# A change to a kernel

A Trainium2 kernel in Tile. Each change is traced through the code before it is run; then its result is given, and at the end why.

## The inputs

From the reference program:

~~~python
kernel_name = 'mk_conv_seq_d2_conv_nchw192_45ec43'
~~~

The reference program's inputs, by name, type and shape:

~~~text
x: float32 [8, 192, 64, 64]
L0_conv_W_in: float32 [384, 192]
L0_conv_W_dw: float32 [384, 1, 3, 3]
L0_conv_b_dw: float32 [384]
L0_conv_W_xd: float32 [16, 384]
L0_conv_W_w: float32 [4608, 16]
L0_conv_W_l: float32 [1536, 16]
L0_conv_W_u: float32 [1536, 16]
L0_conv_W_d: float32 [1536, 16]
L0_conv_w_m: float32 [4]
L0_conv_grn_gamma: float32 [384]
L0_conv_grn_beta: float32 [384]
L0_conv_ln_w: float32 [384]
L0_conv_ln_b: float32 [384]
L0_conv_W_out: float32 [192, 384]
L1_conv_norm1_g: float32 [192]
L1_conv_norm1_b: float32 [192]
L1_conv_qkv_w: float32 [576, 192]
L1_conv_qkv_b: float32 [576]
L1_conv_proj_w: float32 [192, 192]
L1_conv_proj_b: float32 [192]
L1_conv_rpb_table: float32 [225, 6]
L1_conv_temperature: float32 [6, 1, 1]
L1_conv_norm2_g: float32 [192]
L1_conv_norm2_b: float32 [192]
L1_conv_fc1_w: float32 [768, 192]
L1_conv_fc1_b: float32 [768]
L1_conv_fc2_w: float32 [192, 768]
L1_conv_fc2_b: float32 [192]
~~~

## The kernel

This version passes the check below. Parts that the changes do not touch are left out, as marked.

~~~python
import heapq
from contextlib import ExitStack
import numpy as np
import concourse.bass as bass
import concourse.tile as tile
from concourse import mybir
from concourse._compat import with_exitstack
from concourse.masks import make_identity
F32 = mybir.dt.float32
U8 = mybir.dt.uint8
AF = mybir.ActivationFunctionType
ALU = mybir.AluOpType
AX = mybir.AxisListType
PSUM = bass.MemoryType.PSUM
DRAM = bass.MemoryType.DRAM
P = 128
B, DM, H, W = 8, 192, 64, 64
DIN, ND, NS = 384, 4, 16
CT = DIN // P
CH = 8
HEADS, HD, WS = 6, 32, 8
HALF = DM // 2
NG = H // WS
GT = WS * W
NT = GT // P
FF = 4 * DM
NM = FF // P
NR = 3 * NT * 2
RG = 32
NEG = -100.0
LN_EXP = "natural_log_exp_and_others"
def view(ap, dims, offset=0):
    return bass.AP(ap.tensor, ap.offset + offset, [ap.ap[0]] + dims)
class Held:
    def __init__(self, pool, shape, name, bufs=None, tag=None, dtype=F32):
        self.args = pool, shape, dtype, name, tag or name, bufs or pool.bufs
        self.tag, self.bufs = (id(pool), tag or name), bufs or pool.bufs
        self.users, self.left, self.end, self.tile = [], 0, 0.0, None
    def make(self):
        pool, shape, dtype, name, tag, bufs = self.args
        self.tile = pool.tile(shape, dtype, name=name, tag=tag, bufs=bufs)
    def __call__(self):
        return self.tile
class Step:
    def __init__(self, engine, fn, cost, rank, lane, n):
        self.engine, self.fn, self.cost, self.rank, self.lane, self.n = engine, fn, cost, rank, lane, n
        self.before, self.after, self.makes, self.held = 0, [], [], []
        self.ready = self.start = self.end = 0.0
class Plan:
    HOP = 70.0
    TICK, ENTRY = 10240 / 3, 3060.0
    SLACK = 100.0
    def __init__(self):
        self.steps, self.writers, self.readers = [], {}, {}
        self.parts = {}
        self.rank, self.lane = 0.0, 0
# ... lines 57 to 90 left out
        s.before = len(deps)
# ... lines 92 to 94 left out
    def _index(self, items):
        for item in items:
            h = item[0] if isinstance(item, tuple) else item
            self.parts.setdefault(h, set()).add(item)
    def _overlaps(self, item, table):
        h = item[0] if isinstance(item, tuple) else item
        for k in self.parts.get(h, ()):
            if k in table and (k == item or not isinstance(k, tuple) or not isinstance(item, tuple)):
                yield k
# ... lines 104 to 107 left out
        def clock(k):
            if k not in full:
                full[k] = counted.get(k - 1, 0.0) >= self.ENTRY
            return 2.4 if full[k] else 1.2
        def stream(t, cycles, share):
            while cycles > 1e-6:
                k = int(t / self.TICK)
                rate = clock(k)
                m = min(cycles, ((k + 1) * self.TICK - t) * rate + 1e-3)
                counted[k] = counted.get(k, 0.0) + m * share
                cycles -= m
                t += m / rate
            return t
# ... lines 121 to 125 left out
        def startable(s):
            t, need = s.ready, {}
            for h in s.makes:
                q = queues[h.tag, s.lane]
                if q[first[h.tag, s.lane]] is not s:
                    return None
                need[h.tag] = need.get(h.tag, 0) + 1
            for tag, n in need.items():
                if len(slots[tag]) < n:
                    return None
                t = max(t, sorted(slots[tag])[n - 1])
            return t
# ... lines 138 to 196 left out
def tile_ss2d_then_window_attention(ctx: ExitStack, tc: tile.TileContext, a: dict, out: bass.AP):
    nc = tc.nc
    x = a["x"]
    const = ctx.enter_context(tc.tile_pool(name="const", bufs=1))
    queues = [nc.sync, nc.scalar]
    n_loads = 0
    def load(name, src=None, rows=None):
        nonlocal n_loads
        src = a[name] if src is None else src
        shape = list(src.shape)
        t = const.tile([rows or shape[0]] + shape[1:], F32, tag=name, name=name)
        if rows:
            nc.vector.memset(t[HALF:rows], 0.0)
        queues[n_loads % 2].dma_start(t[0 : shape[0]], src)
        n_loads += 1
        return t
    def blank(name, shape, value=None):
        t = const.tile(shape, F32, tag=name, name=name)
        if value is not None:
            nc.vector.memset(t, value)
        return t
    w_in = load("w_in", rows=P)
    vecs = load("vecs")
    w_xd = load("w_xd")
    w_g1 = load("w_g1")
    w_g2 = load("w_g2")
    w_m = load("w_m", a["w_m"].partition_broadcast(P))
    w_out = load("w_out")
    w_qk = load("w_qk", rows=P)
    w_v = load("w_v", rows=P)
    b_v = load("b_v")
    w_pr = load("w_pr", rows=P)
    n1_g = load("n1_g", a["n1_g"].partition_broadcast(P))
    n_cols = load("n_cols")
    temp = load("temp", a["temp"].partition_broadcast(P))
    rpb = load("rpb")
    w_f1 = load("w_f1", rows=P)
    w_f2 = load("w_f2")
    b_f2 = load("b_f2")
    b_dw, gamma, beta, ln_w, ln_b = (vecs[:, k, :] for k in range(5))
    n1_b, n2_g, n2_b = (n_cols[:, k, :] for k in range(3))
    ident = blank("ident", [P, P])
    make_identity(nc, ident)
    ones = blank("ones", [P, P], 1.0)
    mean384 = blank("mean384", [P, P], 1.0 / DIN)
    eps5 = blank("eps5", [P, 1], 1e-5)
    eps7 = blank("eps7", [P, 1], 1e-7)
    neg = blank("neg", [P, 64], NEG)
    hid = [[blank(f"hid{d}_{ct}", [P, (H + 2) * CH], 0.0) for ct in range(CT)] for d in range(ND)]
    xin = [blank(f"xin{k}", [P, WS, W + 2], 0.0) for k in range(2)]
    w_cv = blank("w_cv", [P, CT, 4, 3, RG], 0.0)
    strip = blank("strip", [P, 4, 4 * (W + 2)], 0.0)
    xt = blank("xt", [P, 2, 8, W], 0.0)
    sT, oT, xT = (blank(n, [P, 2, GT], 0.0) for n in ("sT", "oT", "xT"))
    for t in (sT, oT, xT):
        nc.vector.memset(t[HALF : HALF + 1, 1, :], 1.0)
    dram = ctx.enter_context(tc.tile_pool(name="dram", bufs=2, space=DRAM))
    pad = [dram.tile([DIN, H + 2, W + 2], F32, name=f"pad{k}", bufs=1) for k in range(2)]
    for k in range(2):
        for row in (0, H + 1):
            nc.sync.dma_start(
                pad[k][:, row, :].rearrange("(n p) w -> p n w", p=P), hid[0][0][:, 0 : CT * (W + 2)].rearrange("p (n w) -> p n w", n=CT)
            )
    with tc.tile_pool(name="prep", bufs=2) as prep, tc.tile_pool(name="prep_ps", bufs=2, space=PSUM) as prep_ps:
        w_dw = prep.tile([3 * RG, CT * 4 * 3], F32, name="w_dw")
        nc.sync.dma_start(w_dw, a["w_dw"])
        id3 = prep.tile([3 * RG, RG], F32, name="id3")
        nc.vector.tensor_add(id3, ident[0 : 3 * RG, 0:RG], ident[0 : 3 * RG, RG : 2 * RG])
        nc.vector.tensor_add(id3, id3, ident[0 : 3 * RG, 2 * RG : 3 * RG])
        nc.vector.tensor_mul(
# ... lines 267 to 273 left out
        wsum = prep.tile([P, CT], F32, name="wsum")
        nc.vector.tensor_reduce(wsum, w_out, AX.X, ALU.add, negate=True)
        nc.vector.tensor_scalar(wsum, wsum, 1.0 / DM, None, ALU.mult)
        for ct in range(CT):
            nc.vector.tensor_scalar(w_out[:, ct, :], w_out[:, ct, :], wsum[:, ct : ct + 1], None, ALU.add)
        def bias_row(name, dst, products, *more):
            n = dst.shape[-1]
            row = prep.tile([1, n], F32, name="row_" + name)
            nc.sync.dma_start(row, a[name])
            for at in range(0, n, 384):
                m = min(384, n - at)
                ps = prep_ps.tile([P, 512], F32, name="ps_pre")
                for k, (lhsT, rhs) in enumerate(products):
                    nc.tensor.matmul(
                        ps[0:1, 0:m], lhsT=lhsT, rhs=rhs[:, at : at + m], start=k == 0, stop=k == len(products) - 1
                    )
                nc.vector.tensor_add(row[:, at : at + m], row[:, at : at + m], ps[0:1, 0:m])
            for extra in more:
                got = prep.tile([1, n], F32, name="more_" + name)
                nc.sync.dma_start(got, a[extra])
                nc.vector.tensor_add(row, row, got)
            nc.sync.dma_start(dst[HALF : HALF + 1, 1, :], row)
        bias_row("b_qk", w_qk, [(n1_b[:, ci : ci + 1], w_qk[0:HALF, ci, :]) for ci in range(2)])
        for j in range(2):
            ps = prep_ps.tile([P, 512], F32, name="ps_pre")
            for ci in range(2):
                nc.tensor.matmul(
                    ps[0:HALF, 0:1],
                    lhsT=w_v[0:HALF, ci, j * HALF : (j + 1) * HALF],
                    rhs=n1_b[:, ci : ci + 1],
                    start=ci == 0,
                    stop=ci == 1,
                )
            nc.vector.tensor_add(b_v[:, j : j + 1], b_v[:, j : j + 1], ps[0:HALF, 0:1])
        bias_row("b_pr", w_pr, [(b_v[:, j : j + 1], w_pr[0:HALF, j, :]) for j in range(2)], "n1_br")
        bias_row("b_f1", w_f1, [(n2_b[:, ci : ci + 1], w_f1[0:HALF, ci, :]) for ci in range(2)])
        for ci in range(2):
            w = w_f1[0:HALF, ci, :]
            nc.vector.tensor_scalar(w, w, n2_g[:, ci : ci + 1], None, ALU.mult)
        top_b = prep.tile([P, 3], F32, name="top_b")
        nc.vector.tensor_reduce(top_b, rpb, AX.X, ALU.max)
        nc.vector.tensor_sub(rpb, rpb, top_b.unsqueeze(2).to_broadcast([P, 3, 64]))
    spool = ctx.enter_context(tc.tile_pool(name="scan", bufs=2))
    fpool = ctx.enter_context(tc.tile_pool(name="front", bufs=1))
    lpool = ctx.enter_context(tc.tile_pool(name="rows", bufs=3))
    small = ctx.enter_context(tc.tile_pool(name="small", bufs=2))
    g_ps = ctx.enter_context(tc.tile_pool(name="g_ps", bufs=1, space=PSUM))
    n_ps = ctx.enter_context(tc.tile_pool(name="n_ps", bufs=2, space=PSUM))
    u_ps = ctx.enter_context(tc.tile_pool(name="u_ps", bufs=2, space=PSUM))
    l_ps = ctx.enter_context(tc.tile_pool(name="l_ps", bufs=2, space=PSUM))
    nc.scalar.preload_act_table_set(LN_EXP)
    plan = Plan()
# ... lines 326 to 328 left out
    mm = lambda slots, n, share=1.0: (slots * n * 4.0, share)
    dma = lambda n=1: (350.0 * n, 2600.0)
    tiny = (150.0, 90.0)
    def bank(name="lp"):
        return Held(l_ps, [P, 512], name, tag="lp")
    def rsqrt(v, key, shape, name, gain=1.0):
        r = Held(small, shape, name + "_r")
        plan("ACT", tiny, lambda: nc.scalar.activation(r(), v(), AF.Ln), r=[key], w=[r])
        plan("ACT", tiny, lambda: nc.scalar.activation(r(), r(), AF.Exp, scale=-0.5), w=[r])
        def newton():
            nc.gpsimd.tensor_mul(v(), v(), r())
            nc.gpsimd.tensor_mul(v(), v(), r())
            nc.gpsimd.tensor_scalar(v(), v(), -0.5 * gain, 1.5 * gain, ALU.mult, ALU.add)
            nc.gpsimd.tensor_mul(v(), v(), r())
        plan("POOL", (900.0, 60.0), newton, r=[r], w=[key])
    def front(b, xs, xsT):
        xb = x[b].rearrange("(k p) h w -> p k h w", p=HALF)
        padded = pad[b % 2]
        def project(ct, s):
# ... lines 348 to 355 left out
            pin = bank()
            def products():
                out = pin().rearrange("p (h w) -> p h w", h=8)
                for k in range(2):
                    nc.tensor.matmul(
                        out, lhsT=w_in[:, k, ct * P : (ct + 1) * P], rhs=xt[:, k], start=k == 0, stop=k == 1
                    )
# ... lines 363 to 370 left out
            plan(
                "SP",
                dma(),
                lambda: nc.sync.dma_start(own[:, 8 * s + 1 : 8 * s + 9, :], cur),
                r=[("xin", s % 2)],
                w=[("pad", b % 2, ct, s)],
            )
        def convolve(ct, s):
            own = padded[ct * P : (ct + 1) * P]
            pc = bank()
            rows4 = strip.rearrange("p q (h w) -> p q h w", h=4)
            for k in range(2):
                def read(row=8 * s + 4 * k):
                    for dy in range(3):
                        nc.sync.dma_start(
                            strip[dy * RG : (dy + 1) * RG],
                            own[:, row + dy : row + dy + 4, :].rearrange("(q m) h w -> m q (h w)", m=RG),
                        )
                near = [("pad", b % 2, ct, n) for n in range(max(0, s + k - 1), min(NG, s + k + 1))]
                plan("SP", dma(3), read, r=near, w=["strip"])
                def products(k=k):
                    for dx in range(3):
                        for q in range(4):
                            nc.tensor.matmul(
                                pc()[q * RG : (q + 1) * RG, k * 256 : (k + 1) * 256].rearrange("p (h w) -> p h w", h=4),
                                lhsT=w_cv[:, ct, q, dx, :],
                                rhs=rows4[:, q, :, dx : dx + W],
                                start=dx == 0,
                                stop=dx == 2,
                            )
                plan("PE", mm(3, 256), products, r=["strip"], w=[(pc, k)])
            rows = slice(s * 64, (s + 1) * 64)
            st = Held(fpool, [P, CH, 64], "st")
            plan(
                "ACT",
                (650.0, 150.0),
                lambda: nc.scalar.activation(
                    st().rearrange("p t (i c) -> p i c t", c=CH),
                    pc().rearrange("p (i c t) -> p i c t", c=CH, t=CH),
                    AF.Identity,
                    bias=b_dw[:, ct : ct + 1],
                ),
                r=[pc],
                w=[st],
            )
            sn = Held(fpool, [P, 8, W], "sn")
            plan(
                "ACT",
                act(512),
                lambda: nc.scalar.activation(
                    sn(), pc().rearrange("p (h w) -> p h w", h=8), AF.Identity, bias=b_dw[:, ct : ct + 1]
                ),
                r=[pc],
                w=[sn],
            )
            plan("SP", dma(), lambda: nc.sync.dma_start(xs()[:, ct, :, rows], st()), r=[st], w=[(xs, ct, s)])
            plan("SP", dma(), lambda: nc.sync.dma_start(xsT()[:, ct, :, rows], sn()), r=[sn], w=[(xsT, ct, s)])
        for ct in range(CT):
            for s in range(NG + 1):
# ... lines 430 to 433 left out
                yield
    def scan(b, xs, xsT, z, made):
        gx = Held(small, [P, CT, CH], "gx")
        def by(ap, d):
            return ap.rearrange("p (i c) -> p i c", c=CH) if d % 2 == 0 else ap.rearrange("p (c i) -> p c i", c=CH)
        def state(d, ct, row=1):
            s = hid[d][ct]
            return view(s, [[1, 512]], row * CH) if d % 2 == 0 else view(s, [[H + 2, CH], [1, H]], row)
        def like(ap, d):
            return ap if d % 2 == 0 else by(ap, d)
        def proxy(t):
            x0 = Held(spool, [P, CT, 512], "x0", bufs=1)
            plan("SP", dma(), lambda: nc.sync.dma_start(x0(), xs()[:, :, t, :]), r=[xs], w=[x0])
            px = bank()
            def products():
                for ct in range(CT):
                    nc.tensor.matmul(px(), lhsT=w_xd[:, ct, :], rhs=x0()[:, ct, :], start=ct == 0, stop=ct == CT - 1)
# ... lines 451 to 462 left out
            return x0, xe, xo
        def project(dst, w, row, n, col, xp):
            rows = slice(row, row + n)
            nc.tensor.matmul(dst, lhsT=w[rows, col : col + P], rhs=xp[rows, :], start=True, stop=True)
        def tile_of(t, d, ct, xp, x0, y3, last):
# ... lines 468 to 482 left out
            def xv():
                v = by(flat(), d)
                return v[:, :, ::-1] if d == 2 else v[:, ::-1, :] if d == 3 else v
# ... lines 486 to 489 left out
                def start():
                    now = by(view(hid[d][ct], [[1, 512]], CH), d) if d % 2 == 0 else state(d, ct)
                    nc.vector.tensor_mul(now, by(pl(), d), xv())
                plan("DVE", vec(512), start, r=[pl, xd], w=[h_key])
            else:
                g = Held(g_ps, [P, 2, 512], "g")
                nb = Held(n_ps, [P, 512], "nb")
                def gates():
                    project(pl(), w_g1, 96, RG, ch, xp())
                    for r in range(2):
                        project(g()[:, r, :], w_g1, RG * r, RG, ch, xp())
                    project(nb(), w_g1, 64, RG, ch, xp())
# ... lines 502 to 508 left out
                plan("ACT", act(1024), lambda: nc.scalar.activation(ab(), g(), AF.Abs), r=[g], w=[ab])
                def by_state(dst, src, row, n):
                    if d % 2 == 0:
                        nc.vector.tensor_mul(dst, src, view(hid[d][ct], [[CH, n], [1, 512]], row * CH))
                    else:
                        nc.vector.tensor_mul(
                            dst.rearrange("p r (c i) -> p r c i", c=CH),
                            src.rearrange("p r (c i) -> p r c i", c=CH),
                            view(hid[d][ct], [[1, n], [H + 2, CH], [1, H]], row),
                        )
# ... lines 519 to 572 left out
                def both():
                    project(pd(), w_g2, 0, 64, ch, xp())
                    project(pu(), w_g2, 64, 64, ch, xp())
# ... lines 576 to 592 left out
                def onto():
                    y = by(yt(), 0)
                    if d == 2:
                        nc.gpsimd.tensor_add(y, y, by(dx(), 0))
                    else:
                        nc.gpsimd.tensor_add(y, y, dx().rearrange("p (c i) -> p i c", c=CH))
# ... lines 599 to 602 left out
            def means():
                for ct in range(CT):
                    nc.tensor.matmul(pm(), lhsT=mean384, rhs=y3()[:, ct, :], start=ct == 0, stop=ct == CT - 1)
# ... lines 606 to 616 left out
            def variances():
                for tt in range(NT):
                    for ct in range(CT):
                        nc.tensor.matmul(
                            pv()[:, tt : tt + 1],
                            lhsT=sq()[:, ct, tt * P : (tt + 1) * P],
                            rhs=mean384[:, 0:1],
                            start=ct == 0,
                            stop=ct == CT - 1,
                        )
# ... lines 627 to 693 left out
        def total():
            nc.vector.tensor_reduce(gn(), gx(), AX.X, ALU.add)
            nc.vector.tensor_scalar(gn(), gn(), 1e-18, None, ALU.max)
            nc.vector.tensor_copy(gr(), gn())
# ... lines 698 to 701 left out
        def mean_g():
            for ct in range(CT):
                nc.tensor.matmul(
                    pg()[:, 0:1], lhsT=mean384, rhs=gn()[:, ct : ct + 1], start=ct == 0, stop=ct == CT - 1
                )
        plan("PE", mm(3, 128), mean_g, r=[gn], w=[pg])
        sc, bb, rd = Held(small, [P, CT], "sc"), Held(small, [P, CT], "bb"), Held(small, [P, 1], "rd")
        wz = Held(small, [P, CT, DM], "wz")
        def weights():
            nc.vector.tensor_scalar(rd(), pg()[:, 0:1], 1e-6, None, ALU.add)
            nc.vector.reciprocal(rd(), rd())
            nc.vector.tensor_scalar(sc(), gn(), rd(), None, ALU.mult)
            nc.vector.tensor_mul(sc(), sc(), gamma)
            nc.vector.tensor_scalar(sc(), sc(), 1.0, None, ALU.add)
            nc.vector.tensor_mul(bb(), sc(), ln_b)
            nc.vector.tensor_add(bb(), bb(), beta)
            nc.vector.tensor_mul(sc(), sc(), ln_w)
            for ct in range(CT):
                nc.vector.tensor_scalar(wz()[:, ct, :], w_out[:, ct, :], sc()[:, ct : ct + 1], None, ALU.mult)
        plan("DVE", (2000.0, 80.0), weights, r=[pg, gn], w=[rd, sc, bb, wz])
        pb = bank()
        def bias():
            for ct in range(CT):
                nc.tensor.matmul(
                    pb()[0:1, 0:DM], lhsT=bb()[:, ct : ct + 1], rhs=w_out[:, ct, :], start=ct == 0, stop=ct == CT - 1
                )
        plan("PE", mm(3, DM), bias, r=[bb], w=[pb])
        bz = Held(small, [1, DM], "bz")
        plan("ACT", act(DM), lambda: nc.scalar.copy(bz(), pb()[0:1, 0:DM]), r=[pb], w=[bz])
        made[b] = wz, bz
        yield
    def window_row(b, g, z, wz, bz):
        def two_blocks(dst, key, src):
            for ci in range(2):
                pt = bank()
                def turn(ci=ci, pt=pt):
                    for tt in range(NT):
                        nc.tensor.transpose(
                            pt()[0:HALF, tt * P : (tt + 1) * P], src()[:, tt, ci * HALF : (ci + 1) * HALF], ident
                        )
                plan("PE", mm(4, P, 0.75), turn, r=[src], w=[pt])
                plan(
                    "ACT",
                    act(512),
                    lambda ci=ci, pt=pt: nc.scalar.copy(dst[0:HALF, ci, :], pt()[0:HALF, :]),
                    r=[pt],
                    w=[(key, ci)],
                )
        zg = Held(lpool, [P, CT, CH, 64], "six", bufs=2)
        plan("SP", dma(), lambda: nc.sync.dma_start(zg(), z()[:, :, :, g * 64 : (g + 1) * 64]), r=[z], w=[zg])
        s0 = Held(lpool, [P, NT, DM], "s0", bufs=2)
        junk = Held(lpool, [P, DM], "junk", bufs=1)
        for t2 in range(2):
            pz = bank()
            ss = Held(small, [P, 2], "ss")
            for k in range(2):
                def tokens(t2=t2, k=k, pz=pz):
                    tt = 2 * t2 + k
                    for ct in range(CT + 1):
                        for w in range(2):
                            half = pz()[64 * w : 64 * w + 64, k * DM : (k + 1) * DM]
                            if ct < CT:
                                tok = view(zg(), [[CH, 64]], ct * 512 + 2 * tt + w)
                                nc.tensor.matmul(half, lhsT=tok, rhs=wz()[:, ct, :], start=ct == 0, stop=False)
                            else:
                                nc.tensor.matmul(half, lhsT=ones[0:1, 0:64], rhs=bz(), start=False, stop=True)
                plan("PE", mm(4, DM, 0.8), tokens, r=[zg, wz, bz], w=[(pz, k)])
                plan(
                    "ACT",
                    (330.0, 195.0),
                    lambda k=k, pz=pz, ss=ss: nc.scalar.activation(
                        junk(), pz()[:, k * DM : (k + 1) * DM], AF.Square, accum_out=ss()[:, k : k + 1]
                    ),
                    r=[(pz, k)],
                    w=[junk, (ss, k)],
                )
# ... lines 778 to 783 left out
            rsqrt(ss, ss, [P, 2], "ss")
            def scaled(t2=t2, pz=pz, ss=ss):
                for k in range(2):
                    nc.vector.scalar_tensor_tensor(
                        s0()[:, 2 * t2 + k, :],
                        pz()[:, k * DM : (k + 1) * DM],
                        ss()[:, k : k + 1],
                        n1_g,
                        ALU.mult,
                        ALU.mult,
                    )
# ... lines 795 to 800 left out
        for tt in range(NT):
            pq = bank()
            def projected(tt=tt, pq=pq):
                tok = slice(tt * P, (tt + 1) * P)
                for ci in range(2):
                    nc.tensor.matmul(
                        pq()[:, 0:DIN], lhsT=sT[:, ci, tok], rhs=w_qk[:, ci, :], start=ci == 0, stop=ci == 1
                    )
# ... lines 809 to 836 left out
            def values(p2=p2, pv=pv):
                for k in range(2):
                    tok = slice((2 * p2 + k) * P, (2 * p2 + k + 1) * P)
                    for ci in range(2):
                        nc.tensor.matmul(
                            pv()[:, k * DM : (k + 1) * DM],
                            lhsT=sT[:, ci, tok],
                            rhs=w_v[:, ci, :],
                            start=ci == 0,
                            stop=ci == 1,
                        )
# ... lines 848 to 870 left out
        def unit():
            qk_h = qk().rearrange("p t (h d) -> p (t h) d", d=HD)
            nc.vector.tensor_mul(
                qk_h, qk_h, nn().rearrange("p t h -> p (t h)").unsqueeze(2).to_broadcast([P, NT * 12, HD])
            )
# ... lines 876 to 878 left out
        for k in range(4):
            pt = bank()
            def turn(k=k, pt=pt):
                for tt in range(NT):
                    nc.tensor.transpose(
                        pt()[0:HALF, tt * P : (tt + 1) * P], qk()[:, tt, k * HALF : (k + 1) * HALF], ident
                    )
# ... lines 886 to 894 left out
        at = Held(lpool, [P, NR, 64], "six", bufs=2)
        top, kth = (Held(small, [P, NR, 8], n, bufs=1) for n in ("top", "kth"))
        rd = Held(small, [P, NR], "rden")
        for r in range(3):
            pa = bank()
            rng = slice(r * WS, (r + 1) * WS)
            def scores(r=r, pa=pa):
                rows = slice(32 * r, 32 * r + 32)
                for w in range(WS):
                    tok = slice(w * 64, w * 64 + 64)
                    for j in range(2):
                        nc.tensor.matmul(
                            pa()[64 * j : 64 * j + 64, tok],
                            lhsT=qkT[0]()[rows, j, tok],
                            rhs=qkT[1]()[rows, j, tok],
                            start=True,
                            stop=True,
                        )
# ... lines 913 to 920 left out
            for i0 in range(r * WS, (r + 1) * WS, 4):
                def largest(i0=i0):
                    four = range(i0, i0 + 4)
                    rest = [small.tile([P, 64], F32, name="rest", bufs=4) for _ in four]
                    for i in four:
                        nc.vector.max(top()[:, i, :], at()[:, i, :])
                    for i in four:
                        nc.vector.match_replace(rest[i - i0], top()[:, i, :], at()[:, i, :], -3.0e38)
                    for i in four:
                        nc.vector.max(kth()[:, i, :], rest[i - i0])
# ... lines 931 to 935 left out
            def mask(rng=rng, less=less):
                nc.vector.tensor_tensor(
                    less(), at()[:, rng, :], kth()[:, rng, 7:].to_broadcast([P, WS, 64]), ALU.is_lt
                )
                nc.vector.copy_predicated(
                    at()[:, rng, :], less(), neg.unsqueeze(1).to_broadcast([P, WS, 64])
                )
# ... lines 943 to 962 left out
            def denominators(part=part, rng=rng):
                nc.vector.tensor_reduce(rd()[:, rng], part(), AX.X, ALU.add)
                nc.vector.reciprocal(rd()[:, rng], rd()[:, rng])
# ... lines 966 to 977 left out
        for r in range(3):
            pt = bank()
            def turn(r=r, pt=pt):
                for p in range(NT):
                    i = r * WS + 2 * p
                    nc.tensor.transpose(
                        pt()[:, p * P : (p + 1) * P], at()[:, i : i + 2, :].rearrange("p w m -> p (w m)"), ident
                    )
# ... lines 986 to 995 left out
        def attend():
            for p in range(NT):
                for j in range(2):
                    for r in range(3):
                        for w in range(2):
                            nc.tensor.matmul(
                                po[w]()[32 * r : 32 * r + 32, (j * NT + p) * 64 : (j * NT + p + 1) * 64],
                                lhsT=v()[64 * w : 64 * w + 64, p, j * HALF + 32 * r : j * HALF + 32 * r + 32],
                                rhs=aT()[64 * w : 64 * w + 64, r, p, 64 * j : 64 * j + 64],
                                start=True,
                                stop=True,
                            )
# ... lines 1008 to 1020 left out
        plan.lane = 3
        x2, xn = (Held(lpool, [P, NT, DM], n, bufs=1) for n in ("x2", "xn"))
        for t2 in range(2):
# ... lines 1024 to 1026 left out
            def projected(t2=t2, pp=pp):
                for k in range(2):
                    tok = slice((2 * t2 + k) * P, (2 * t2 + k + 1) * P)
                    for j in range(2):
                        nc.tensor.matmul(
                            pp()[:, k * DM : (k + 1) * DM],
                            lhsT=oT[:, j, tok],
                            rhs=w_pr[:, j, :],
                            start=j == 0,
                            stop=j == 1,
                        )
# ... lines 1038 to 1049 left out
            def moments(t2=t2, stats=stats, mv=mv):
                for k in range(2):
                    nc.vector.bn_stats(stats()[:, k, :], x2()[:, 2 * t2 + k, :])
                    nc.vector.bn_aggr(mv()[:, k, :], stats()[:, k, :])
# ... lines 1054 to 1062 left out
            def normed(t2=t2, mv=mv, sd=sd):
                for k in range(2):
                    tt = 2 * t2 + k
                    nc.vector.tensor_scalar(
                        xn()[:, tt, :], x2()[:, tt, :], mv()[:, k, 0:1], sd()[:, k : k + 1], ALU.subtract, ALU.mult
                    )
            plan("DVE", (600.0, 90.0), normed, r=[(x2, t2), mv, sd], w=[(xn, t2)])
            yield
        two_blocks(xT, "xT", xn)
        yield
        for hf in range(2):
            hd = Held(lpool, [P, NM, 256], "hd", bufs=1)
            for m2 in range(NM // 2):
                ph = bank()
                def widened(hf=hf, m2=m2, ph=ph):
                    tok = slice(hf * 256, hf * 256 + 256)
                    for k in range(2):
                        cols = slice((2 * m2 + k) * P, (2 * m2 + k + 1) * P)
                        for ci in range(2):
                            nc.tensor.matmul(
                                ph()[:, k * 256 : (k + 1) * 256],
                                lhsT=w_f1[:, ci, cols],
                                rhs=xT[:, ci, tok],
                                start=ci == 0,
                                stop=ci == 1,
                            )
                plan("PE", mm(4, 256), widened, r=["xT"], w=[ph])
                plan(
                    "ACT",
                    act(512),
                    lambda hd=hd, m2=m2, ph=ph: nc.scalar.copy(
                        hd()[:, 2 * m2 : 2 * m2 + 2, :].rearrange("p k n -> p (k n)"), ph()
                    ),
                    r=[ph],
                    w=[(hd, m2)],
                )
                yield
            def gelu(hd=hd):
                nc.scalar.activation(hd(), hd(), AF.Gelu)
                nc.scalar.preload_act_table_set(LN_EXP)
            plan("ACT", (4000.0, 120.0), gelu, w=[hd])
            yield
            pf = bank()
            def narrowed(hf=hf, hd=hd, pf=pf):
                for k in range(2):
                    dst = pf()[0:HALF, k * 256 : (k + 1) * 256]
                    for m in range(NM):
                        nc.tensor.matmul(
                            dst,
                            lhsT=w_f2[:, m, k * HALF : (k + 1) * HALF],
                            rhs=hd()[:, m, :],
                            start=m == 0,
                            stop=False,
                        )
                    for q in range(2):
                        nc.tensor.matmul(
                            dst[:, q * P : (q + 1) * P],
                            lhsT=x2()[:, 2 * hf + q, k * HALF : (k + 1) * HALF],
                            rhs=ident,
                            start=False,
                            stop=q == 1,
                        )
            plan("PE", mm(14, 256, 0.75), narrowed, r=[hd, x2], w=[pf])
            ot = Held(lpool, [HALF, 2, WS, 32], "ot", bufs=1)
            def results(pf=pf, ot=ot):
                for k in range(2):
                    nc.scalar.activation(
                        ot()[:, k].rearrange("p i (c t) -> p c t i", c=4),
                        pf()[0:HALF, k * 256 : (k + 1) * 256].rearrange("p (c t i) -> p c t i", c=4, t=CH),
                        AF.Identity,
                        bias=b_f2[:, k : k + 1],
                    )
            plan("ACT", (1150.0, 120.0), results, r=[pf], w=[ot])
            def put(hf=hf, ot=ot):
                o = out[b].rearrange("(k p) h w -> p k h w", p=HALF)[:, :, g * WS : (g + 1) * WS]
                for k in range(2):
                    nc.sync.dma_start(o[:, k, :, 32 * hf : 32 * hf + 32], ot()[:, k])
            plan("SP", dma(2), put, r=[ot], w=[("out", b, g, hf)])
            yield
        plan.lane = 1
    def windows(b, z, made):
        for g in range(NG):
            yield from window_row(b, g, z, *made[b])
    def written_down(b, lane, length, ahead, steps):
        plan.lane = lane
        k = 0
        plan.rank = b - ahead
        for _ in steps:
            k += 1
            plan.rank = b + min(1.0, k / length) - ahead
    made, scans, sums = {}, {}, {}
    for b in range(-1, B + 1):
        if 0 <= b < B:
            sums[b] = Held(dram, [P, CT, CH, 512], "z")
            written_down(b, 0, CH * 12 + 1, 0.2, scan(b, *scans[b], sums[b], made))
        if 0 <= b - 1 < B:
            written_down(b, 1, NG * 30, 0.1, windows(b - 1, sums[b - 1], made))
        if b + 1 < B:
            scans[b + 1] = tuple(Held(dram, [P, CT, CH, 512], n) for n in ("xs", "xsT"))
            written_down(b, 2, CT * 9, 0.0, front(b + 1, *scans[b + 1]))
    kinds = mybir.EngineType
    with tc.manual_schedule(engines={kinds.PE, kinds.Activation, kinds.DVE, kinds.Pool, kinds.SP}):
        for s in plan.order():
            for h in s.makes:
                h.make()
            s.fn()
def _laid_out(i):
    z = lambda *s: np.zeros(s, np.float32)
    f = lambda n: np.asarray(i[n])
    rows = lambda a, n: np.ascontiguousarray(a.reshape(-1, n, a.shape[-1]).transpose(1, 0, 2))
    cols = lambda a, n: np.ascontiguousarray(a.reshape(-1, n).T)
    L0, L1 = "L0_conv_", "L1_conv_"
    w_xd = z(P, CT, P)
    w_g1, w_g2 = z(P, ND * DIN), z(P, ND * DIN)
    for r in range(4):
        w_xd[:, :, RG * r : RG * r + NS] = rows(f(L0 + "W_xd").T, P)
    gates = f(L0 + "W_w").reshape(3, ND * DIN, NS)
    for r, w in enumerate([gates[0], gates[1], gates[2], f(L0 + "W_l")]):
        w_g1[RG * r : RG * r + NS] = w.T
    w_g2[0:NS], w_g2[64 : 64 + NS] = f(L0 + "W_d").T, f(L0 + "W_u").T
    qkv_w = f(L1 + "qkv_w").reshape(3, 3, 2, HD, DM).transpose(0, 2, 1, 3, 4)
    qkv_b = f(L1 + "qkv_b").reshape(3, 3, 2, HD).transpose(0, 2, 1, 3)
    proj = f(L1 + "proj_w").reshape(DM, 3, 2, HD).transpose(2, 1, 3, 0)
    at = np.stack(np.meshgrid(np.arange(WS), np.arange(WS), indexing="ij")).reshape(2, -1)
    at = at.reshape(2, WS, WS).transpose(0, 2, 1).reshape(2, -1)
    rel = at[:, :, None] - at[:, None, :] + WS - 1
    rpb = f(L1 + "rpb_table")[rel[0] * (2 * WS - 1) + rel[1]]
    rpb = rpb.reshape(64, 64, 3, 2).transpose(3, 0, 2, 1).reshape(P, 3, 64)
    vec = [f(L0 + n) for n in ("b_dw", "grn_gamma", "grn_beta", "ln_w", "ln_b")]
    ncol = [f(L1 + n) for n in ("norm1_b", "norm2_g", "norm2_b")]
    laid = {
        "x": f("x"),
        "w_in": rows(f(L0 + "W_in").T, HALF),
        "w_dw": f(L0 + "W_dw").reshape(CT, 4, RG, 3, 3).transpose(3, 2, 0, 1, 4).reshape(3 * RG, CT * 12),
        "vecs": np.stack([cols(v, P) for v in vec], 1),
        "w_xd": w_xd,
        "w_g1": w_g1,
        "w_g2": w_g2,
        "w_m": f(L0 + "w_m"),
        "w_out": rows(f(L0 + "W_out").T, P),
        "w_qk": rows(qkv_w[:2].reshape(2 * DM, DM).T, HALF),
        "b_qk": qkv_b[:2].reshape(1, 2 * DM),
        "w_v": rows(qkv_w[2].reshape(DM, DM).T, HALF),
        "b_v": cols(qkv_b[2].reshape(DM), HALF),
        "w_pr": rows(proj.reshape(DM, DM), HALF),
        "b_pr": f(L1 + "proj_b").reshape(1, DM),
        "n1_g": f(L1 + "norm1_g"),
        "n1_br": f(L1 + "norm1_b").reshape(1, DM),
        "n_cols": np.stack([cols(v, HALF) for v in ncol], 1),
        "temp": f(L1 + "temperature").reshape(3, 2).T.reshape(HEADS),
        "rpb": rpb,
        "w_f1": rows(f(L1 + "fc1_w").T, HALF),
        "b_f1": f(L1 + "fc1_b").reshape(1, FF),
        "w_f2": rows(f(L1 + "fc2_w").T, P),
        "b_f2": cols(f(L1 + "fc2_b"), HALF),
    }
    return {k: np.ascontiguousarray(v) for k, v in laid.items()}
def kernel(**inputs):
    import concourse.bacc as bacc
    from concourse.bass_utils import run_bass_kernel_spmd
    nc = bacc.Bacc("TRN2", target_bir_lowering=False, num_devices=1)
    arrays = {f"in_{k}_dram": v for k, v in _laid_out(inputs).items()}
    args = {
        n[3:-5]: nc.dram_tensor(n, v.shape, mybir.dt.from_np(v.dtype), kind="ExternalInput").ap()
        for n, v in arrays.items()
    }
    out = nc.dram_tensor("out_0_dram", (B, DM, H, W), F32, kind="ExternalOutput").ap()
    with tile.TileContext(nc) as tc:
        tile_ss2d_then_window_attention(tc, args, out)
    r = run_bass_kernel_spmd(nc, [arrays], core_ids=[0])
    return r.results[0]["out_0_dram"]
~~~

## The check

Each version is built for the chip and then run in the instruction-level simulator with its race detector on. The run must end, and the outputs must be finite and agree with the reference within bounds. A version can fail by a data race, a semaphore race, a deadlock, NaN or inf, wrong values, a read of memory that it has not written, or a refusal by the build. The simulator fills memory that was never written with NaN and refuses most reads of bytes that still belong to an earlier tile. Tile gives a tile its slot at its first write; tiles of one tag take their slots in the order in which the code first writes them, while other ready work may be reordered; a deadlock over slots is found when the kernel is built.

## Change 1, to the kernel above

~~~diff
--- before.py
+++ after.py
@@ -227,14 +227,16 @@
     b_v = load("b_v")
     w_pr = load("w_pr", rows=P)
     n1_g = load("n1_g", a["n1_g"].partition_broadcast(P))
-    n_cols = load("n_cols")
+    n1_b = load("n1_b")
+    n2_gb = load("n2_gb")
     temp = load("temp", a["temp"].partition_broadcast(P))
     rpb = load("rpb")
-    w_f1 = load("w_f1", rows=P)
+    w_f1 = load("w_f1")
+    b_f1 = load("b_f1")
     w_f2 = load("w_f2")
     b_f2 = load("b_f2")
     b_dw, gamma, beta, ln_w, ln_b = (vecs[:, k, :] for k in range(5))
-    n1_b, n2_g, n2_b = (n_cols[:, k, :] for k in range(3))
+    n2_g, n2_b = (n2_gb[:, k, :] for k in range(2))
     ident = blank("ident", [P, P])
     make_identity(nc, ident)
     ones = blank("ones", [P, P], 1.0)
@@ -245,10 +247,11 @@
     hid = [[blank(f"hid{d}_{ct}", [P, (H + 2) * CH], 0.0) for ct in range(CT)] for d in range(ND)]
     xin = [blank(f"xin{k}", [P, WS, W + 2], 0.0) for k in range(2)]
     w_cv = blank("w_cv", [P, CT, 4, 3, RG], 0.0)
-    strip = blank("strip", [P, 4, 4 * (W + 2)], 0.0)
+    strips = [blank(f"strip{k}", [P, 4, 4 * (W + 2)], 0.0) for k in range(2)]
     xt = blank("xt", [P, 2, 8, W], 0.0)
-    sT, oT, xT = (blank(n, [P, 2, GT], 0.0) for n in ("sT", "oT", "xT"))
-    for t in (sT, oT, xT):
+    xT = blank("xT", [P, 2, GT])
+    sT, oT = (blank(n, [P, 2, GT], 0.0) for n in ("sT", "oT"))
+    for t in (sT, oT):
         nc.vector.memset(t[HALF : HALF + 1, 1, :], 1.0)
     dram = ctx.enter_context(tc.tile_pool(name="dram", bufs=2, space=DRAM))
     pad = [dram.tile([DIN, H + 2, W + 2], F32, name=f"pad{k}", bufs=1) for k in range(2)]
@@ -306,9 +309,16 @@
                 )
             nc.vector.tensor_add(b_v[:, j : j + 1], b_v[:, j : j + 1], ps[0:HALF, 0:1])
         bias_row("b_pr", w_pr, [(b_v[:, j : j + 1], w_pr[0:HALF, j, :]) for j in range(2)], "n1_br")
-        bias_row("b_f1", w_f1, [(n2_b[:, ci : ci + 1], w_f1[0:HALF, ci, :]) for ci in range(2)])
+        ps = prep_ps.tile([P, 512], F32, name="ps_pre")
+        for m in range(NM):
+            cols = slice(m * P, (m + 1) * P)
+            for ci, n in enumerate((P, 64)):
+                nc.tensor.matmul(
+                    ps[:, m : m + 1], lhsT=w_f1[0:n, ci, cols], rhs=n2_b[0:n, ci : ci + 1], start=ci == 0, stop=ci == 1
+                )
+        nc.vector.tensor_add(b_f1, b_f1, ps[:, 0:NM])
         for ci in range(2):
-            w = w_f1[0:HALF, ci, :]
+            w = w_f1[:, ci, :]
             nc.vector.tensor_scalar(w, w, n2_g[:, ci : ci + 1], None, ALU.mult)
         top_b = prep.tile([P, 3], F32, name="top_b")
         nc.vector.tensor_reduce(top_b, rpb, AX.X, ALU.max)
@@ -378,17 +388,18 @@
         def convolve(ct, s):
             own = padded[ct * P : (ct + 1) * P]
             pc = bank()
-            rows4 = strip.rearrange("p q (h w) -> p q h w", h=4)
             for k in range(2):
-                def read(row=8 * s + 4 * k):
+                strip = strips[k]
+                def read(row=8 * s + 4 * k, strip=strip):
                     for dy in range(3):
                         nc.sync.dma_start(
                             strip[dy * RG : (dy + 1) * RG],
                             own[:, row + dy : row + dy + 4, :].rearrange("(q m) h w -> m q (h w)", m=RG),
                         )
                 near = [("pad", b % 2, ct, n) for n in range(max(0, s + k - 1), min(NG, s + k + 1))]
-                plan("SP", dma(3), read, r=near, w=["strip"])
-                def products(k=k):
+                plan("SP", dma(3), read, r=near, w=[("strip", k)])
+                rows4 = strip.rearrange("p q (h w) -> p q h w", h=4)
+                def products(k=k, rows4=rows4):
                     for dx in range(3):
                         for q in range(4):
                             nc.tensor.matmul(
@@ -398,7 +409,7 @@
                                 start=dx == 0,
                                 stop=dx == 2,
                             )
-                plan("PE", mm(3, 256), products, r=["strip"], w=[(pc, k)])
+                plan("PE", mm(3, 256), products, r=[("strip", k)], w=[(pc, k)])
             rows = slice(s * 64, (s + 1) * 64)
             st = Held(fpool, [P, CH, 64], "st")
             plan(
@@ -757,14 +768,14 @@
             for k in range(2):
                 def tokens(t2=t2, k=k, pz=pz):
                     tt = 2 * t2 + k
-                    for ct in range(CT + 1):
+                    for ct in range(CT):
                         for w in range(2):
                             half = pz()[64 * w : 64 * w + 64, k * DM : (k + 1) * DM]
-                            if ct < CT:
-                                tok = view(zg(), [[CH, 64]], ct * 512 + 2 * tt + w)
-                                nc.tensor.matmul(half, lhsT=tok, rhs=wz()[:, ct, :], start=ct == 0, stop=False)
-                            else:
-                                nc.tensor.matmul(half, lhsT=ones[0:1, 0:64], rhs=bz(), start=False, stop=True)
+                            tok = view(zg(), [[CH, 64]], ct * 512 + 2 * tt + w)
+                            nc.tensor.matmul(half, lhsT=tok, rhs=wz()[:, ct, :], start=ct == 0, stop=False)
+                    nc.tensor.matmul(
+                        pz()[:, k * DM : (k + 1) * DM], lhsT=ones[0:1, :], rhs=bz(), start=False, stop=True
+                    )
                 plan("PE", mm(4, DM, 0.8), tokens, r=[zg, wz, bz], w=[(pz, k)])
                 plan(
                     "ACT",
@@ -1068,76 +1079,84 @@
                     )
             plan("DVE", (600.0, 90.0), normed, r=[(x2, t2), mv, sd], w=[(xn, t2)])
             yield
-        two_blocks(xT, "xT", xn)
+        for ci in range(2):
+            pt = bank()
+            def turn(ci=ci, pt=pt):
+                for tt in range(NT):
+                    cols = slice(tt * P, (tt + 1) * P)
+                    if ci == 0:
+                        nc.tensor.transpose(pt()[:, cols], xn()[:, tt, 0:P], ident)
+                    for k in range(2 * ci):
+                        nc.tensor.matmul(
+                            pt()[64 * k : 64 * k + 64, cols], lhsT=xn()[:, tt, P:DM], rhs=ident, start=True, stop=True
+                        )
+            plan("PE", mm(4, P), turn, r=[xn], w=[pt])
+            plan("ACT", act(GT), lambda ci=ci, pt=pt: nc.scalar.copy(xT[:, ci, :], pt()), r=[pt], w=[("xT", ci)])
         yield
-        for hf in range(2):
-            hd = Held(lpool, [P, NM, 256], "hd", bufs=1)
-            for m2 in range(NM // 2):
-                ph = bank()
-                def widened(hf=hf, m2=m2, ph=ph):
-                    tok = slice(hf * 256, hf * 256 + 256)
-                    for k in range(2):
-                        cols = slice((2 * m2 + k) * P, (2 * m2 + k + 1) * P)
-                        for ci in range(2):
-                            nc.tensor.matmul(
-                                ph()[:, k * 256 : (k + 1) * 256],
-                                lhsT=w_f1[:, ci, cols],
-                                rhs=xT[:, ci, tok],
-                                start=ci == 0,
-                                stop=ci == 1,
-                            )
-                plan("PE", mm(4, 256), widened, r=["xT"], w=[ph])
+        hd = Held(lpool, [P, NM, GT], "hd", bufs=1)
+        for m2 in range(NM // 2):
+            ph = [bank() for _ in range(2)]
+            def widened(m2=m2, ph=ph):
+                for k in range(2):
+                    cols = slice((2 * m2 + k) * P, (2 * m2 + k + 1) * P)
+                    nc.tensor.matmul(ph[k](), lhsT=w_f1[:, 0, cols], rhs=xT[:, 0, :], start=True, stop=False)
+                for k in range(2):
+                    cols = slice((2 * m2 + k) * P, (2 * m2 + k + 1) * P)
+                    own = slice(64 * k, 64 * k + 64)
+                    nc.tensor.matmul(ph[k](), lhsT=w_f1[own, 1, cols], rhs=xT[own, 1, :], start=False, stop=True)
+            plan("PE", mm(3, GT), widened, r=["xT"], w=ph)
+            for k in range(2):
                 plan(
                     "ACT",
-                    act(512),
-                    lambda hd=hd, m2=m2, ph=ph: nc.scalar.copy(
-                        hd()[:, 2 * m2 : 2 * m2 + 2, :].rearrange("p k n -> p (k n)"), ph()
+                    act(600),
+                    lambda m=2 * m2 + k, p=ph[k]: nc.scalar.activation(
+                        hd()[:, m, :], p(), AF.Identity, bias=b_f1[:, m : m + 1]
                     ),
-                    r=[ph],
-                    w=[(hd, m2)],
-                )
-                yield
-            def gelu(hd=hd):
-                nc.scalar.activation(hd(), hd(), AF.Gelu)
-                nc.scalar.preload_act_table_set(LN_EXP)
-            plan("ACT", (4000.0, 120.0), gelu, w=[hd])
+                    r=[ph[k]],
+                    w=[(hd, 2 * m2 + k)],
+                )
             yield
+        def gelu():
+            nc.scalar.activation(hd(), hd(), AF.Gelu)
+            nc.scalar.preload_act_table_set(LN_EXP)
+        plan("ACT", (5400.0, 120.0), gelu, w=[hd])
+        yield
+        o = out[b, :, g * WS : (g + 1) * WS, :]
+        for ci in range(2):
             pf = bank()
-            def narrowed(hf=hf, hd=hd, pf=pf):
-                for k in range(2):
-                    dst = pf()[0:HALF, k * 256 : (k + 1) * 256]
-                    for m in range(NM):
-                        nc.tensor.matmul(
-                            dst,
-                            lhsT=w_f2[:, m, k * HALF : (k + 1) * HALF],
-                            rhs=hd()[:, m, :],
-                            start=m == 0,
-                            stop=False,
-                        )
-                    for q in range(2):
-                        nc.tensor.matmul(
-                            dst[:, q * P : (q + 1) * P],
-                            lhsT=x2()[:, 2 * hf + q, k * HALF : (k + 1) * HALF],
-                            rhs=ident,
-                            start=False,
-                            stop=q == 1,
-                        )
-            plan("PE", mm(14, 256, 0.75), narrowed, r=[hd, x2], w=[pf])
-            ot = Held(lpool, [HALF, 2, WS, 32], "ot", bufs=1)
-            def results(pf=pf, ot=ot):
-                for k in range(2):
-                    nc.scalar.activation(
-                        ot()[:, k].rearrange("p i (c t) -> p c t i", c=4),
-                        pf()[0:HALF, k * 256 : (k + 1) * 256].rearrange("p (c t i) -> p c t i", c=4, t=CH),
-                        AF.Identity,
-                        bias=b_f2[:, k : k + 1],
-                    )
-            plan("ACT", (1150.0, 120.0), results, r=[pf], w=[ot])
-            def put(hf=hf, ot=ot):
-                o = out[b].rearrange("(k p) h w -> p k h w", p=HALF)[:, :, g * WS : (g + 1) * WS]
-                for k in range(2):
-                    nc.sync.dma_start(o[:, k, :, 32 * hf : 32 * hf + 32], ot()[:, k])
-            plan("SP", dma(2), put, r=[ot], w=[("out", b, g, hf)])
+            n = GT // (ci + 1)
+            def narrowed(ci=ci, pf=pf, n=n):
+                def sums(lhsT, rhs, at, k, **flags):
+                    dst = pf()[64 * k : 64 * k + 64] if ci else pf()
+                    nc.tensor.matmul(dst[:, at : at + rhs.shape[-1]], lhsT=lhsT, rhs=rhs, **flags)
+                chs = slice(P, DM) if ci else slice(0, P)
+                for m in range(NM):
+                    for k in range(ci + 1):
+                        sums(w_f2[:, m, chs], hd()[:, m, k * 256 :][:, 0:n], 0, k, start=m == 0, stop=False)
+                for q in range(n // P):
+                    for k in range(ci + 1):
+                        sums(x2()[:, 2 * k + q, chs], ident, q * P, k, start=False, stop=q == n // P - 1)
+            plan("PE", mm(7, n), narrowed, r=[hd, x2], w=[pf])
+            ot = Held(lpool, [P, WS, n // WS], f"ot{ci}", bufs=1)
+            plan(
+                "ACT",
+                (1150.0 if ci == 0 else 680.0, 120.0),
+                lambda ci=ci, pf=pf, ot=ot, n=n: nc.scalar.activation(
+                    ot().rearrange("p i ct -> p ct i"),
+                    pf()[:, 0:n].rearrange("p (ct i) -> p ct i", i=WS),
+                    AF.Identity,
+                    bias=b_f2[:, ci : ci + 1],
+                ),
+                r=[pf],
+                w=[ot],
+            )
+            def put(ci=ci, ot=ot):
+                if ci == 0:
+                    nc.sync.dma_start(o[0:P], ot())
+                else:
+                    for k in range(2):
+                        nc.sync.dma_start(o[P:DM, :, 32 * k : 32 * k + 32], ot()[64 * k : 64 * k + 64])
+            plan("SP", dma(1 + ci), put, r=[ot], w=[("out", b, g, ci)])
             yield
         plan.lane = 1
     def windows(b, z, made):
@@ -1156,7 +1175,7 @@
             sums[b] = Held(dram, [P, CT, CH, 512], "z")
             written_down(b, 0, CH * 12 + 1, 0.2, scan(b, *scans[b], sums[b], made))
         if 0 <= b - 1 < B:
-            written_down(b, 1, NG * 30, 0.1, windows(b - 1, sums[b - 1], made))
+            written_down(b, 1, NG * 25, 0.1, windows(b - 1, sums[b - 1], made))
         if b + 1 < B:
             scans[b + 1] = tuple(Held(dram, [P, CT, CH, 512], n) for n in ("xs", "xsT"))
             written_down(b, 2, CT * 9, 0.0, front(b + 1, *scans[b + 1]))
@@ -1189,7 +1208,7 @@
     rpb = f(L1 + "rpb_table")[rel[0] * (2 * WS - 1) + rel[1]]
     rpb = rpb.reshape(64, 64, 3, 2).transpose(3, 0, 2, 1).reshape(P, 3, 64)
     vec = [f(L0 + n) for n in ("b_dw", "grn_gamma", "grn_beta", "ln_w", "ln_b")]
-    ncol = [f(L1 + n) for n in ("norm1_b", "norm2_g", "norm2_b")]
+    twice = lambda a: np.stack([a[0:P], np.concatenate([a[P:DM]] * 2)], 1)
     laid = {
         "x": f("x"),
         "w_in": rows(f(L0 + "W_in").T, HALF),
@@ -1208,19 +1227,20 @@
         "b_pr": f(L1 + "proj_b").reshape(1, DM),
         "n1_g": f(L1 + "norm1_g"),
         "n1_br": f(L1 + "norm1_b").reshape(1, DM),
-        "n_cols": np.stack([cols(v, HALF) for v in ncol], 1),
+        "n1_b": cols(f(L1 + "norm1_b"), HALF),
+        "n2_gb": np.stack([twice(f(L1 + n)) for n in ("norm2_g", "norm2_b")], 1),
         "temp": f(L1 + "temperature").reshape(3, 2).T.reshape(HEADS),
         "rpb": rpb,
-        "w_f1": rows(f(L1 + "fc1_w").T, HALF),
-        "b_f1": f(L1 + "fc1_b").reshape(1, FF),
+        "w_f1": twice(f(L1 + "fc1_w").T),
+        "b_f1": cols(f(L1 + "fc1_b"), P),
         "w_f2": rows(f(L1 + "fc2_w").T, P),
-        "b_f2": cols(f(L1 + "fc2_b"), HALF),
+        "b_f2": twice(f(L1 + "fc2_b")),
     }
     return {k: np.ascontiguousarray(v) for k, v in laid.items()}
 def kernel(**inputs):
     import concourse.bacc as bacc
     from concourse.bass_utils import run_bass_kernel_spmd
-    nc = bacc.Bacc("TRN2", target_bir_lowering=False, num_devices=1)
+    nc = bacc.Bacc("TRN2", target_bir_lowering=False, num_devices=1, dynamic_dma_scratch_size=512)
     arrays = {f"in_{k}_dram": v for k, v in _laid_out(inputs).items()}
     args = {
         n[3:-5]: nc.dram_tensor(n, v.shape, mybir.dt.from_np(v.dtype), kind="ExternalInput").ap()
~~~

### Trace

1. The hunks, in order.
 - Loads: `n_cols` splits into `n1_b` and `n2_gb`; `w_f1` loses `rows=P`; `b_f1` becomes a resident tile.
 - Blanks: `strip` becomes `strips[0..1]`; `xT` loses its zero fill and its ones row.
 - Prep: the `b_f1` row is replaced by matmuls into `ps_pre` columns 0 to 5; the scaling covers 128 partitions.
 - `convolve`: one strip per `k`, keys `("strip", k)`.
 - `tokens`: one bias matmul over 128 partitions of `pz`.
 - MLP: new `turn`, `widened` with two `lp` banks, `hd` of `[P, 6, 512]`, `narrowed` by channel block, tags `ot0` and `ot1`.
 - Lane length becomes `NG * 25`.
 - Host: `twice` layouts.
 - Builder: `dynamic_dma_scratch_size=512`.

2. Host shapes. `twice(fc1_w.T)` takes `[192, 768]` to `[128, 2, 768]`: block 0 holds channels 0-127, block 1 holds channels 128-191 twice. `n2_gb` stacks two `[128, 2]` arrays into `[128, 2, 2]`, so `n2_gb[:, k, :]` is `[128, 2]`. `b_f1` is `cols(768, 128)`, giving `[128, 6]` with hidden unit m*128+p at (p, m). `b_f2` is `[128, 2]`. `n1_b` stays `[96, 2]`, which the `b_qk` and `b_v` products need. Every new `load` name has an entry in `laid`.

3. Prep products. For m=0, ci=0: `w_f1[0:128, 0, 0:128]` with `n2_b[0:128, 0:1]`, start true. ci=1 uses only `[0:64]`, so the duplicated channels are not counted twice. For m=5 the columns are 640:768. Each start clears the bank's written-bits, but the preceding column's group has already stopped and its data stays, since the Trainium skill's PSUM page says bits are cleared and not data. `tensor_add(b_f1, b_f1, ps[:, 0:NM])` reads six written columns. Is `w_f1` scaled before these products? The scaling is written afterwards and Tile tracks that write after read. `n2_g` has 128 valid rows in both columns.

4. Strips. Each is zeroed over 128 partitions, so rows 96-127, which the DMAs never touch, are finite for the K=128 products. `read` binds `strip` and `products` binds `rows4` as defaults, so the late call picks the correct buffer. In `_overlaps`, `("strip", 0)` and `("strip", 1)` are distinct tuples, while the next `s` meets the same key and is ordered behind its reader. The row range and `near` are unchanged.

5. `tokens`. For w=0, start at ct=0 covers quadrants 0-1; w=1 covers quadrants 2-3. After ct=2 all bits in the 192 columns are set. The bias matmul has lhsT `[1, 128]`, rhs `[1, 192]`, output `[128, 192]`, start false, so it adds everywhere. For k=1, the starts clear bits in columns of k=0, whose group was stopped by its own bias matmul; step `(pz, 0)`, the first user of `pz`, precedes. Sum unchanged.

6. `xT` without fill: is any part read unwritten? ci=0: four transposes fill `pt` `[128, 512]`. ci=1: `range(2)` gives outputs at partitions 0-63 and 64-127 with lhsT `[128, 64]` and identity `[128, 128]`, over all four tt. Both banks are full, and the copy writes `xT[:, ci, :]` whole. `widened` reads key `"xT"`, which overlaps both tuples.

7. `widened`, m2=0. Banks ph[0], ph[1] each get a K=128, N=512 product with start, then K=64: k=0 from partitions 0-63, k=1 from 64-127. Weights and moving data share the base partition. N=512 fp32 is exactly one bank. Could the two row tiles collide? The skill warns about different row tiles into one bank; here row tile 0 writes ph[0] and row tile 64 writes ph[1]. The earlier writer of each bank is a full-array matmul, and matmuls start and complete in program order. m2=2 uses columns 512:640 and 640:768. This closes.

8. Two `lp` slots in one step. `startable` needs `len(slots[tag]) >= 2`, and `l_ps` has two buffers. The ACT consumers need only `hd` in addition. `hd` has one slot, released by the previous row's `narrowed`; both of those `pf` banks come earlier in the lane-3 `lp` queue than this `ph`, so they are already issued. Could another lane hold one bank while waiting for lane 3 to get past `widened`? That would need a lane-1 bank whose evacuation waits on a later lane-3 read, such as `oT` being overwritten. The code deciding this, in `order` and around `po`, is left out, so this stays a residual doubt and not a finding.

9. ACT into `hd`. Defaults `m=2 * m2 + k, p=ph[k]` bind early; m runs 0 to 5, so all 3072 columns are written before `gelu`. The bias `b_f1[:, m:m+1]` is added before the gelu, as the old ones row did. `hd` is assigned once per generator frame, so the free-variable closures are sound.

10. `narrowed`. ci=0: rhs `hd[:, m, 0:512]`, output `[128, 512]`; then q=0..3 adds `x2()[:, q, 0:128]` transposed at q*128, stopping at q=3. ci=1: n=256, k=0 writes partitions 0-63 from tokens 0-255, k=1 partitions 64-127 from tokens 256-511. The interleaved groups sit in different quadrants, so the start at k=1 leaves k=0's bits alone. Residual tiles are 2k+q = 0,1 and 2,3. Exact cover.

11. Output. Token = ct*8+i; `"p (ct i) -> p ct i"` lands at `ot[p, i, ct]`, with ct 64 or 32 wide. This matches the old (c t i) order. `o[0:P]` is `[128, 8, 64]`; `o[P:DM, :, 32k:32k+32]` is `[64, 8, 32]` from `ot[64k:64k+64]`. `b_f2[:, 1]` is duplicated for both halves. All outputs are covered once. `ot0` and `ot1` are separate tags, each written whole.

12. Space. Growth per partition: strip 4224 B, `hd` 6144 B, `ot` 1024 B, and under 100 B of small columns, about 11.5 KB. The scratch falls from the 16 KiB reserve to 512 B, freeing 15872 B, so the total shrinks. Does anything use that scratch? It serves GpSimd-issued DMAs; every printed DMA is on `nc.sync` or `nc.scalar`. The Trainium skill does not say whether the builder takes 512. PSUM stays at 2+2+2+2 banks if `u_ps` holds one tag.

13. Weighing. Layouts, accumulation bits and coverage all close. The riskiest new access is the K=64 pair at row tiles 0 and 64 in `widened`, closed by `ph[k]()` giving each its own bank. What remains is the two-bank request under the hidden planner and the small scratch, neither shown to fail. The forecast is a pass.

Verdict before the run: it passes the check (chance of passing: 82 in 100).

### Result

The version passed the check.

## Why change 1 passed

A near version read memory that it had not written, or went out of bounds:

~~~text
RuntimeError: Attempt to read data for psum tensor lp_8528 (id: 822) accessed memory that's potentially conflicting with
  - lp_8437 (line 41, id: 815)
~~~

From that version to this one:

~~~diff
--- before.py
+++ after.py
@@ -1126,5 +1126,5 @@
             pf = bank()
             n = GT // (ci + 1)
-            def narrowed(ci=ci, pf=pf):
+            def narrowed(ci=ci, pf=pf, n=n):
                 def sums(lhsT, rhs, at, k, **flags):
                     dst = pf()[64 * k : 64 * k + 64] if ci else pf()
~~~

The easiest place to break is the loop `for ci in range(2)` around `narrowed`. Each trip sets `n = GT // (ci + 1)`, so n is 512 and then 256. The bodies run later, at `s.fn()` under `plan.order()`, as the printed driver shows. `def narrowed(ci=ci, pf=pf, n=n)` freezes n for each trip. For ci=0 the products then write columns 0:512 of `pf`, and the activation, with its own `n=n`, reads `pf()[:, 0:n]`, the same 512.

The near version differs only in lacking `n=n` on `narrowed`. By Python's closure rule, its ci=0 body sees the last n, 256, once the generator has moved on. It takes `hd()[:, m, k * 256 :][:, 0:n]` at 256 columns and runs `range(n // P)` for two residual tiles, so columns 256:512 stay unwritten. The activation still reads 512. Those bytes belong to an earlier `lp` tile, which fits the message: reading `lp_8528` conflicts with `lp_8437`. The message does not name the instruction, but the one differing line changes only what `narrowed` writes, and this activation is the only reader of `pf`. The rule comes from the code, and the simulator's ownership check reports it.

The trace in hindsight. The forecast was right. Step 10 decided the case: its widths, "output `[128, 512]`" for ci=0 and n=256 for ci=1, hold, but it never cites `n=n`, the default that makes them hold when the body runs late. Step 9 tested late binding for `m`, `p` and `hd` only, and step 13 named the row-tile pair as riskiest. 

Recounted: strip 4224 B, `hd` 6144 B and `ot` 1024 B of growth, and 15872 B freed. The result settles the two-slot doubt of step 8, which rested on the left-out part of `order`, and the builder's acceptance of 512 in step 12. The row-tile argument of step 7 on a chip is not settled by the simulator.

To carry over. When a loop plans closures that run later, and the change gives each trip its own width, check that both the writing and the reading closure bind that width as a default. Then compare the columns written with those read at the last trip's value.
